# Gated delta-rule attention layer followed by a ternary-weight feed-forward layer

A Trainium2 kernel in raw Bass, and a series of changes to it. Each change is traced through the code, then its result is given.

The kernel walks over tiles of 128 rows, in the first phase alternating between the two batch entries, and gives each engine its own instruction stream. In the first phase `front` normalises a tile, projects it on the tensor engine, runs a four-tap convolution with SiLU and computes the gates, while `main` carries the chunked delta-rule state, the output projection and the residual. The result goes to `x2_dram`, and a second phase reads it back for the feed-forward layer with ternary weights. In that first phase eight PSUM banks are shared by named uses in the fixed order of `USES`, guarded by `filled` and `emptied` counters. Most other order comes from semaphores that count a fixed number of increments per tile, `PER_TILE` and `PER2`, and from the completion counts of the transfers.

## The inputs

The reference program's inputs, by name, type and shape:

~~~text
L0_attn_x: float32 [2, 4096, 512]
L0_attn_W_qkvz: float32 [512, 4096]
L0_attn_W_ba: float32 [512, 16]
L0_attn_conv_w: float32 [3072, 1, 4]
L0_attn_dt_bias: float32 [8]
L0_attn_A_log: float32 [8]
L0_attn_norm_weight: float32 [128]
L0_attn_W_out: float32 [1024, 512]
L0_ffn_weight: float32 [512, 512]
L0_ffn_ln_gamma: float32 [512]
L0_ffn_ln_beta: float32 [512]
~~~

## The kernel

This version passes the check below. Parts that the changes do not touch are left out, as marked.

~~~python
from contextlib import ExitStack
import numpy as np
import concourse.bass as bass
from concourse import mybir
F32 = mybir.dt.float32
F16 = mybir.dt.float16
BF16 = mybir.dt.bfloat16
ACT = mybir.ActivationFunctionType
ALU = mybir.AluOpType
AX = mybir.AxisListType
P = 128
C = 512
H = 8
D = 128
CH = 64
NCH = P // CH
NP = H // 2
NU = NCH * NP
KC = C // P
TAPS = 4
HALO = TAPS - 1
LEVELS = 6
NCONV = 3 * H
LN_EPS = 1e-5
L2_EPS = 1e-6
RMS_EPS = 1e-6
FFN_LN_EPS = 1e-3
FFN_EPS = 1e-5
QB = 128.0
GROUPS = ["k0", "k1", "q0", "q1", "v0", "v1", "z0", "z1"]
FIRST_TILE = {"q0": 0, "q1": 4, "k0": 8, "k1": 12, "v0": 16, "v1": 20, "z0": 24, "z1": 28}
USES = {
    0: ["xT", "k0", "gsum", "q0", "v0", "z0"],
    1: ["gates", "k1", "gmat", "q1", "ss_k", "v1", "ss_q", "z1"],
    2: ["hT0", "hT1", "y"],
    3: ["TLT1", "TLT2", "TLT3", "TLT4", "aw0", "aw1"],
    4: ["kT0", "scores0", "kS0", "dSodd0", "kS1", "dSodd1"],
    5: ["kT1", "scores1", "qS0", "qS1"],
    6: ["vT0", "ULU1", "ULU2", "ULU3", "ULU4", "ULU5", "dSeven0", "dSeven1"],
    7: ["vT1", "LT0", "LT1", "LT2", "LT3", "LT4", "LT5", "w0", "w1"],
}
BANK = {name: bank for bank, names in USES.items() for name in names}
PER_TILE = {
    "x_stats": 2, "x_eps": 1, "x_rstd": 1, "x_norm": 1, "halo_ready": 1, "border_kept": 1,
    "conv_step": 96, "tanh_ready": 8, "silu_ready": 6, "square_ready": 4,
    "gate_in": 2, "gate_exp": 2, "gate_ln": 1, "gate_g": 3, "g_rhs": 1,
    "gsum_ready": 1, "exp_ready": 2, "norm_pow": 1, "coef_ready": 7, "F_ready": 1,
    "A_ready": 2, "L_ready": 6, "U0_ready": 1, "Ubd_ready": 5,
    "o_square": 2, "o_var": 4, "o_rstd": 2, "o_scale": 2, "o_norm": 2,
    "y_stats": 2, "y_eps": 1, "y_rstd": 1, "x2_ready": 1,
    "f_stats": 2, "f_eps": 1, "f_rstd": 1, "f_norm": 1, "f_affine": 2, "f_max": 2,
}
NCONST = 4 * P + LEVELS * P + 3 * CH
# ... lines 54 to 64 left out
def build(nc, x, w_qkvz, w_ba, conv_w, dt_bias, a_log, norm_w, w_out, w_ffn, ln_g, ln_b, consts, out, x2_dram):
    B, T, _ = x.shape
    assert B == 2 and T % P == 0
    TILES = T // P
    N = B * TILES
    x_rows = x.rearrange("b t c -> (b t) c")
    out_rows = out.rearrange("b t c -> (b t) c")
    with ExitStack() as ctx:
        def sb(name, shape, dt=F32):
            return ctx.enter_context(nc.sbuf_tensor(name, shape, dt))
        def sem(name):
            return ctx.enter_context(nc.semaphore(name))
        bank = [ctx.enter_context(nc.psum_tensor(f"bank{i}", [P, 512], F32)) for i in range(8)]
# ... lines 78 to 130 left out
        vs = sb("vs", [P, NU, D])
        at = sb("at", [P, NU, CH])
        att = sb("att", [P, NU, 2 * CH])
        lbd = sb("lbd", [P, 2, NU, 2 * CH])
        pc = sb("pc", [P, NU, CH])
        pbd = sb("pbd", [P, NU, 2 * CH])
        tc_ = sb("tc", [P, NU, CH])
        uc = sb("uc", [P, NU, CH])
        ubd = sb("ubd", [P, NU, 2 * CH])
        S = sb("S", [P, B, H, D])
        ys = sb("ys", [P, NP, D])
        ws = sb("ws", [P, NP, D])
        qs = sb("qs", [P, NP, D])
        o = sb("o", [P, NP, D])
        oss = sb("oss", [P, NP])
        ov = sb("ov", [P, NP])
        orr = sb("orr", [P, NP])
        of = sb("of", [P, NP])
        on = o
        hT = sb("hT", [P, H, P])
        yst = sb("yst", [P, 6])
        ymv = sb("ymv", [P, 2])
        yve = sb("yve", [P, 1])
        yr = sb("yr", [P, 1])
        yn = sb("yn", [P, C])
        x2 = xs
        fn = yn
        fmx = sb("fmx", [P, 1])
        gmax = sb("gmax", [P, 1])
        ld = [sem(f"weights_loaded{k}") for k in range(3)]
        x_loaded = [sem(f"x_loaded{b}") for b in range(B)]
        x2_stored = [sem(f"x2_stored{b}") for b in range(B)]
        setup = {e: sem(f"setup_{e}") for e in ("dve", "act", "pool")}
        filled = [sem(f"bank{k}_filled") for k in range(8)]
        emptied = [sem(f"bank{k}_emptied") for k in range(8)]
        s = {name: sem(name) for name in PER_TILE}
        steps = {name: sem(f"steps_{name}") for name in ("SP", "DVE", "Pool")}
        def after(eng, name, n, k):
            if not (isinstance(n, int) and n * PER_TILE[name] + k == 0):
                eng.wait_ge(s[name], n * PER_TILE[name] + k)
        def after_all(eng, name, n):
            after(eng, name, n, PER_TILE[name])
        def stand_alone(eng):
            eng.sem_inc(steps[eng.engine.name], 1)
        def until_filled(eng, name, n):
            b = BANK[name]
            eng.wait_ge(filled[b], n * len(USES[b]) + USES[b].index(name) + 1)
        def until_free(eng, name, n):
            b = BANK[name]
            v = n * len(USES[b]) + USES[b].index(name)
            if not (isinstance(v, int) and v == 0):
                eng.wait_ge(emptied[b], v)
        def drained(eng, name, n):
            b = BANK[name]
            eng.wait_ge(emptied[b], n * len(USES[b]) + USES[b].index(name) + 1)
        def fill(name, ins):
            ins.then_inc(filled[BANK[name]], 1)
        def empty(name, ins):
            ins.then_inc(emptied[BANK[name]], 1)
        def rows(n_tile, b):
            return bass.ds(b * T + n_tile * P, P)
        def half(hp):
            return slice(hp * CH, (hp + 1) * CH)
        def over(ap, shape):
            return ap.unsqueeze(2).broadcast_to(shape)
# ... lines 196 to 207 left out
        def reuse(words):
            taken[0] += words
            return space[:, taken[0] - words:taken[0]]
# ... lines 211 to 221 left out
        y_scale = sb("y_scale", [P, 2])
        wf_loaded = sem("ffn_weight_loaded")
        x2_loaded = [sem(f"x2_loaded{b}") for b in range(2)]
        out_stored = [sem(f"out_stored{b}") for b in range(2)]
        setup2 = {e: sem(f"ffn_setup_{e}") for e in ("dve", "pool")}
        PER2 = {"a_stats": 2, "a_eps": 1, "a_rstd": 1, "a_norm": 1, "a_affine": 2, "a_clip": 1, "a_high": 1,
                "a_low": 1, "a_T": 1, "a_copy": 1, "b_y": 1, "b_stats": 2, "b_eps": 2, "b_rstd": 1, "b_scale": 1,
                "b_norm": 1, "b_out": 1}
        s2 = {name: sem(f"ffn_{name}") for name in PER2}
        def after2(eng, name, n, k=None):
            eng.wait_ge(s2[name], n * PER2[name] + (PER2[name] if k is None else k))
        def tiles_of2(run, prepare, finish):
            prepare(0, 0, True)
            if N > 2:
                with run.Fori(0, N // 2 - 1) as t:
                    prepare(t * 2 + 1, 1, False)
                    finish(t * 2, 0)
                    prepare(t * 2 + 2, 0, False)
                    finish(t * 2 + 1, 1)
            prepare(N - 1, 1, False)
            finish(N - 2, 0)
            finish(N - 1, 1)
        block = ctx.enter_context(nc.Block())
        @block.sync
        def _(sp):
            def load(n, t, b):
                if not (isinstance(t, int) and t == 0):
                    sp.wait_ge(x2_stored[b], t * 16)
                    stand_alone(sp)
                    sp.wait_ge(s["f_norm"], n - 1)
                stand_alone(sp)
                sp.dma_start(xs[:, b, :], x_rows[rows(t, b), :]).then_inc(x_loaded[b], 16)
            def store(n, t, b):
                after_all(sp, "x2_ready", n)
                stand_alone(sp)
                sp.dma_start(x2_dram[rows(t, b), :], x2[:, b, :]).then_inc(x2_stored[b], 16)
            sp.dma_start(cst[:, :], consts).then_inc(ld[0], 16)
            load(0, 0, 0)
            sp.dma_start(wba[:, :, :], w_ba.rearrange("(k p) n -> p k n", p=P)).then_inc(ld[0], 16)
            for hp in range(2):
                for c in range(NCH):
                    for src, dst in ((dt_bias, dtb), (a_log, neg_a)):
                        v = src.rearrange("(p h) -> h p", h=2)[hp:hp + 1, :].broadcast_to([CH, NP])
                        sp.dma_start(dst[half(hp), c, :], v, allow_slow_non_contiguous=True).then_inc(ld[0], 16)
            for k in range(KC):
                sp.dma_start(wq[:, k, :], w_qkvz[k * P:(k + 1) * P, :]).then_inc(ld[1], 16)
            sp.dma_start(cw[:, :, :], conv_w.rearrange("(s p) o k -> p s (o k)", p=P)).then_inc(ld[1], 16)
            sp.dma_start(nw[:, :], norm_w.rearrange("(p o) -> p o", o=1)).then_inc(ld[2], 16)
            sp.dma_start(wo[:, :, :], w_out.rearrange("(h p) n -> p h n", p=P)).then_inc(ld[2], 16)
            for src, dst in ((ln_g, gam), (ln_b, bet)):
                v = src.rearrange("(o c) -> o c", o=1).broadcast_to([P, C])
                sp.dma_start(dst[:, :], v).then_inc(ld[2], 16)
            if TILES > 1:
                with sp.Fori(0, TILES - 1) as t:
                    load(t * 2 + 1, t, 1)
                    store(t * 2, t, 0)
                    load(t * 2 + 2, t + 1, 0)
                    store(t * 2 + 1, t, 1)
            t = TILES - 1
            load(2 * t + 1, t, 1)
            store(2 * t, t, 0)
            store(2 * t + 1, t, 1)
            for b in range(B):
                sp.wait_ge(x2_stored[b], 16 * TILES)
            def prepare(n, b, first):
                if not first:
                    sp.wait_ge(s2["b_out"], n - 1)
                stand_alone(sp)
                sp.dma_start(xs[:, b, :], x2_dram[bass.ds(n * P, P), :]).then_inc(x2_loaded[b], 16)
            def finish(n, b):
                after2(sp, "b_out", n)
                stand_alone(sp)
                sp.dma_start(out_rows[bass.ds(n * P, P), :], res[:, b, :]).then_inc(out_stored[b], 16)
            after_all(sp, "f_max", N - 1)
            until_filled(sp, "y", N - 1)
            sp.dma_start(wf, w_ffn.rearrange("(k p) n -> p k n", p=P)).then_inc(wf_loaded, 16)
            tiles_of2(sp, prepare, finish)
            for b in range(2):
                sp.wait_ge(out_stored[b], 16 * (N // 2))
        @block.tensor
        def _(pe):
            def front(n, t, b):
                after_all(pe, "x_norm", n)
                until_free(pe, "xT", n)
                for k in range(KC):
                    mm = pe.transpose(bank[0][:, k * P:(k + 1) * P], xn[:, k * P:(k + 1) * P], ident)
                fill("xT", mm)
                yield
                drained(pe, "xT", n)
                until_free(pe, "gates", n)
                for c in range(NCH):
                    for k in range(KC):
                        for hp in range(2):
                            cols = wba[:, k, :].rearrange("q (p h s) -> q p h s", p=NP, h=2)[:, :, hp, :]
                            mm = pe.matmul(bank[1][half(hp), c * H:(c + 1) * H], xnT[:, k, c * CH:(c + 1) * CH], cols,
                                           start=(k == 0), stop=(k == KC - 1))
                fill("gates", mm)
                yield
                def lengths(name, sel):
                    after(pe, "square_ready", n, 2 * sel)
                    until_free(pe, name, n)
                    for c in range(NCH):
                        for p in range(NP):
                            mm = pe.matmul(bank[1][:, c * NP + p:c * NP + p + 1],
                                           sq[:, p // 2, c, 2 * (p % 2):2 * (p % 2) + 2, :],
                                           ones[:, :], start=True, stop=True)
                    fill(name, mm)
                for name in GROUPS:
                    if isinstance(n, int) and n == 0 and name == "k0":
                        pe.wait_ge(ld[1], 16 * (KC + 1))
                    until_free(pe, name, n)
                    for i in range(4):
                        sel, h = divmod(FIRST_TILE[name] + i, H)
                        col = h * 4 * D + sel * D
                        for k in range(KC):
                            mm = pe.matmul(bank[BANK[name]][:, i * P:(i + 1) * P], wq[:, k, col:col + D],
                                           xnT[:, k, :], start=(k == 0), stop=(k == KC - 1))
                        if i == 1:
                            yield
                    fill(name, mm)
                    if name == "v0":
                        lengths("ss_k", 1)
                    if name == "z0":
                        lengths("ss_q", 2)
                    yield
                    if name == "k1":
                        after_all(pe, "gate_g", n)
                        until_free(pe, "gsum", n)
                        for i, m in enumerate((tri_bd, ones_bd, head0, head1[:, :])):
                            mm = pe.matmul(bank[0][:, i * NU:(i + 1) * NU], m, g[:, :], start=True, stop=True)
                        fill("gsum", mm)
                        after_all(pe, "g_rhs", n)
                        until_free(pe, "gmat", n)
                        pe.matmul(bank[1][:, :], ones_bd, g_rhs[:, :, :], start=True, stop=False)
                        fill("gmat", pe.matmul(bank[1][:, :], ident_bf[:, :], neg_bf[:, :, :], start=False, stop=True))
                        yield
                yield
            def main(n, t, b, other):
                more = lambda: next(other, None)
                after(pe, "silu_ready", n, 6)
                for what, src in (("kT", qk[:, b, :, H:2 * H, :]), ("vT", vch[:, :, :, :])):
                    for c in range(NCH):
# ... lines 364 to 381 left out
                def units(name, lhs, rhs):
                    until_free(pe, name, n)
                    for u in range(NU):
                        mm = pe.matmul(bank[BANK[name]][:, u * CH:(u + 1) * CH], lhs[:, u, :], rhs(u),
                                       start=True, stop=True)
                    fill(name, mm)
# ... lines 388 to 390 left out
                for lev in range(1, LEVELS):
                    after(pe, "L_ready", n, lev + 1)
                    drained(pe, "LT0" if lev == 1 else f"TLT{lev - 1}", n)
                    units(f"LT{lev}", lbd[:, lev % 2], lambda u: tc_[:, u, :])
                    more()
                    drained(pe, f"LT{lev}", n)
                    after(pe, "Ubd_ready", n, lev)
                    if lev < LEVELS - 1:
# ... lines 399 to 401 left out
                for c in range(NCH):
                    if c > 0:
                        drained(pe, f"dSodd{c - 1}", n)
                    for name, first in ((f"kS{c}", H), (f"qS{c}", 0)):
                        until_free(pe, name, n)
# ... lines 407 to 414 left out
                    if c == 0:
                        drained(pe, "scores1", n)
                        after(pe, "Ubd_ready", n, LEVELS - 1)
                        drained(pe, f"ULU{LEVELS - 1}", n)
                    drained(pe, f"kS{c}", n)
                    until_free(pe, f"w{c}", n)
                    for p in range(NP):
# ... lines 422 to 424 left out
                    more()
                    drained(pe, f"w{c}", n)
                    drained(pe, f"kT{c}", n)
                    for hp, name in ((0, f"dSeven{c}"), (1, f"dSodd{c}")):
                        until_free(pe, name, n)
# ... lines 430 to 445 left out
                for _ in other:
                    pass
                drained(pe, "hT1", n)
                until_free(pe, "y", n)
                for h in range(H):
                    mm = pe.matmul(bank[2][:, :], hT[:, h, :], wo[:, h, :], start=(h == 0), stop=(h == H - 1))
                fill("y", mm)
            pe.wait_ge(ld[0], 16 * 10)
            pe.wait_ge(setup["dve"], 9)
            tiles_of(pe, front, main)
            def prepare(n, b, first):
                after2(pe, "a_high", n)
                after2(pe, "a_low", n)
                xt = bank[b][:, :].bitcast(F16)
                for i in range(2):
                    for k in range(KC):
                        mm = pe.transpose(xt[:, (i * KC + k) * P:(i * KC + k + 1) * P],
                                          xqh[:, i, k * P:(k + 1) * P], ident_h)
                mm.then_inc(s2["a_T"], 1)
            def finish(n, b):
                after2(pe, "a_copy", n)
                for i in range(2):
                    for k in range(KC):
                        mm = pe.matmul(bank[2 + b][:, :], xqT[:, b, i * KC + k, :], w_tern[:, k, :],
                                       start=(i == 0 and k == 0), stop=(i == 1 and k == KC - 1))
                mm.then_inc(s2["b_y"], 1)
# ... lines 472 to 474 left out
        def _(act):
            def tanh_of(name, n, b):
                i = GROUPS.index(name)
                if i >= 2:
                    after(act, "silu_ready", n, i - 1)
                if name[0] == "z":
                    until_filled(act, name, n)
# ... lines 482 to 486 left out
            def square_of(name, n, b):
                i = GROUPS.index(name)
                after(act, "silu_ready", n, i + 1)
                f = FIRST_TILE[name]
                if i >= 2:
                    until_filled(act, "ss_k", n)
                act.activation(sq[:, i % 2], qk[:, b, :, f:f + 4, :], ACT.Square).then_inc(s["square_ready"], 1)
            def front(n, t, b):
                until_filled(act, "xT", n)
                xT = act.activation(xnT[:, :, :], bank[0][:, :].rearrange("p (k t) -> p k t", k=KC), ACT.Copy)
                empty("xT", xT)
                yield
                yield
                after_all(act, "halo_ready", n)
                for i, name in enumerate(GROUPS):
                    yield
                    if name[0] != "z":
                        until_filled(act, name, n)
                        f = FIRST_TILE[name]
                        cp = act.activation(raw[:, f:f + 4, HALO:], bank[BANK[name]][:, :].rearrange(
                            "p (i t) -> p i t", i=4), ACT.Copy)
                        empty(name, cp)
                    if i >= 1:
                        tanh_of(GROUPS[i - 1], n, b)
                    if i >= 2 and i - 2 < 4:
                        square_of(GROUPS[i - 2], n, b)
                    if name == "k0":
                        after_all(act, "gate_in", n)
                        act.activation(e_sp[:, :], y_abs[:, :], ACT.Exp, scale=-1.0).then_inc(s["gate_exp"], 1)
                        act.activation(t_beta[:, :], ba[:, 0, :], ACT.Tanh, scale=0.5).then_inc(s["gate_exp"], 1)
                        after(act, "gate_exp", n, 1)
                        act.activation(l_sp[:, :], e_sp[:, :], ACT.Ln, bias=1.0).then_inc(s["gate_ln"], 1)
                    yield
                    if name == "k1":
                        yield
                    if name == "q0":
                        drained(act, "gsum", n)
                        act.activation(ex[:, b, :], gs[:, :], ACT.Exp).then_inc(s["exp_ready"], 1)
                        drained(act, "gmat", n)
                        act.activation(dec[:, :, :], dec[:, :, :], ACT.Exp).then_inc(s["exp_ready"], 1)
                tanh_of("z1", n, b)
                yield
            def main(n, t, b, other):
# ... lines 530 to 537 left out
                for lev in range(1, LEVELS):
                    until_filled(act, f"LT{lev}", n)
                    src = bank[7][:, :].rearrange("p (u i) -> p u i", u=NU)
                    act.activation(pc[:, :, :], src, ACT.Copy)
                    for hp in range(2):
                        cp = act.activation(pbd[half(hp), :, half(hp)], src[half(hp)], ACT.Copy)
                    empty(f"LT{lev}", cp)
                    more()
                    if lev < LEVELS - 1:
                        drained(act, f"ULU{lev}", n)
                        for hp in range(2):
                            cp = act.activation(ubd[half(hp), :, half(hp)], uc[half(hp), :, :], ACT.Copy)
                        cp.then_inc(s["Ubd_ready"], 1)
                    more()
                for c in range(NCH):
                    until_filled(act, f"qS{c}", n)
                    after(act, "o_square", n, c)
                    for p in range(NP):
                        u = c * NP + p
                        cp = act.activation(qs[:, p, :], bank[5][:, p * D:(p + 1) * D], ACT.Copy,
                                            scale=ex[:, b, u:u + 1])
                    empty(f"qS{c}", cp)
                    more()
                    until_filled(act, f"w{c}", n)
                    cp = act.activation(ws[:, :, :], bank[7][:, :].rearrange("p (q d) -> p q d", q=NP), ACT.Copy)
                    empty(f"w{c}", cp)
                    more()
                    drained(act, f"aw{c}", n)
                    for p in range(NP):
                        last = act.activation(qs[:, p, :], o[:, p, :], ACT.Square, accum_out=oss[:, p:p + 1])
                    last.then_inc(s["o_square"], 1)
                    more()
                    more()
                for _ in other:
                    pass
            act.wait_ge(ld[0], 16 * 10)
            act.activation(neg_a[:, :, :], neg_a[:, :, :], ACT.Exp).then_inc(setup["act"], 1)
            act.wait_ge(setup["dve"], 9)
            tiles_of(act, front, main)
            def prepare(n, b, first):
                after2(act, "a_clip", n)
                act.activation(xqh[:, 0, :], xc, ACT.Copy).then_inc(s2["a_high"], 1)
                after2(act, "a_T", n)
                act.activation(xqT[:, b].rearrange("p k t -> p (k t)"), bank[b][:, :].bitcast(F16), ACT.Copy).then_inc(
                    s2["a_copy"], 1)
            def finish(n, b):
                pass
# ... lines 585 to 587 left out
        def _(dve):
            def silu_of(name, n, b):
# ... lines 590 to 595 left out
                else:
                    src = cv[:, i % 2].rearrange("p c i t -> p c (i t)")
                    t1 = th[:, i % 2].rearrange("p (c x) -> p c x", c=NCH)
                    dst = vch[:, :, f - 2 * H:f - 2 * H + 4, :] if name[0] == "v" else qk[:, b, :, f:f + 4, :]
                    dst = dst.rearrange("p c i t -> p c (i t)")
                mul = dve.scalar_tensor_tensor(out=dst, in0=t1, scalar=1.0, in1=src, op0=ALU.add, op1=ALU.mult)
                if name[0] == "z":
                    empty(name, mul)
                else:
                    mul.then_inc(s["silu_ready"], 1)
            def front(n, t, b):
                dve.wait_ge(x_loaded[b], t * 16 + 16)
                dve.bn_stats(xst[:, :], xs[:, b, :]).then_inc(s["x_stats"], 1)
                after(dve, "x_stats", n, 1)
                stand_alone(dve)
                dve.bn_aggr(xmv[:, :], xst[:, :]).then_inc(s["x_stats"], 1)
                after(dve, "x_stats", n, 2)
                dve.tensor_scalar(xve[:, :], xmv[:, 1:2], LN_EPS, None, ALU.add).then_inc(s["x_eps"], 1)
                after_all(dve, "x_rstd", n)
                dve.tensor_scalar(xn[:, :], xs[:, b, :], xmv[:, 0:1], xr[:, 0:1], ALU.subtract, ALU.mult).then_inc(
                    s["x_norm"], 1)
                yield
                until_filled(dve, "gates", n)
                src = bank[1][:, 0:NCH * H].rearrange("q (u s) -> q s u", s=2)
                cp = dve.tensor_copy(ba[:, :, :], src)
                empty("gates", cp)
                drained(dve, "gates", n)
                dve.tensor_tensor(y_dt[:, :], ba[:, 1, :], dtb[:, :, :].rearrange("q c p -> q (c p)"), ALU.add).then_inc(
                    s["gate_in"], 1)
                after(dve, "gate_in", n, 1)
                dve.scalar_tensor_tensor(out=y_abs[:, :], in0=y_dt[:, :], scalar=-1.0, in1=y_dt[:, :], op0=ALU.mult,
                                         op1=ALU.max).then_inc(s["gate_in"], 1)
                yield
                for i, name in enumerate(GROUPS):
                    yield
                    if name[0] != "z":
                        drained(dve, name, n)
                        after(dve, "silu_ready", n, max(i - 1, 0))
                        f = FIRST_TILE[name]
                        for tap in range(TAPS):
                            for j in range(4):
                                c4 = cv[:, i % 2, :, j, :]
                                src = raw[:, f + j, tap:tap + P].rearrange("p (c t) -> p c t", c=NCH)
                                w1 = cw[:, f + j, tap:tap + 1]
                                if tap == 0:
                                    op = dve.tensor_scalar(c4, src, w1, None, ALU.mult)
                                else:
                                    after(dve, "conv_step", n, 16 * i + 4 * tap + j - 3)
                                    op = dve.scalar_tensor_tensor(out=c4, in0=src, scalar=w1, in1=c4,
                                                                  op0=ALU.mult, op1=ALU.add)
                                op.then_inc(s["conv_step"], 1)
                    for kind, at_group, us in (("ss_k", "v0", slice(NU, 2 * NU)), ("ss_q", "z0", slice(0, NU))):
# ... lines 648 to 655 left out
                    if name == "k0":
                        after_all(dve, "gate_ln", n)
                        dve.scalar_tensor_tensor(out=sp[:, :], in0=y_dt[:, :], scalar=0.0, in1=l_sp[:, :],
                                                 op0=ALU.max, op1=ALU.add).then_inc(s["gate_g"], 1)
                        after(dve, "gate_exp", n, 2)
                        dve.tensor_scalar(beta[:, :], t_beta[:, :], 1.0, 0.5, ALU.add, ALU.mult).then_inc(s["gate_g"], 1)
# ... lines 662 to 673 left out
                silu_of("z1", n, b)
                drained(dve, "ss_q", n)
                cf = coef[:, b]
                dve.reciprocal(rk2[:, :], sse[:, NU:]).then_inc(s["coef_ready"], 1)
# ... lines 678 to 690 left out
            def main(n, t, b, other):
# ... lines 692 to 720 left out
                for lev in range(1, LEVELS):
                    more()
                    src6 = bank[6][:, :].rearrange("p (u i) -> p u i", u=NU)
                    if lev < LEVELS - 1:
                        until_filled(dve, f"TLT{lev}", n)
                        src3 = bank[3][:, :].rearrange("p (u i) -> p u i", u=NU)
                        drained(dve, "LT0" if lev == 1 else f"TLT{lev - 1}", n)
                        op = dve.tensor_tensor(tc_[:, :, :], tc_[:, :, :], src3, ALU.subtract)
                        empty(f"TLT{lev}", op)
# ... lines 730 to 732 left out
                        else:
                            drained(dve, f"ULU{lev - 1}", n)
                        op = dve.tensor_tensor(uc[:, :, :], uc[:, :, :], src6, ALU.subtract)
                    else:
                        until_filled(dve, f"ULU{lev}", n)
                        drained(dve, f"ULU{lev - 1}", n)
                        for hp in range(2):
                            op = dve.tensor_tensor(ubd[half(hp), :, half(hp)], uc[half(hp), :, :], src6[half(hp)],
# ... lines 741 to 743 left out
                for c in range(NCH):
                    us = slice(c * NP, (c + 1) * NP)
                    until_filled(dve, f"kS{c}", n)
                    if c == 0:
                        drained(dve, "vT1", n)
                    for p in range(NP):
                        u = c * NP + p
# ... lines 751 to 767 left out
                    until_filled(dve, f"aw{c}", n)
                    drained(dve, f"qS{c}", n)
                    op = dve.tensor_tensor(o[:, :, :], qs[:, :, :], bank[3][:, :].rearrange("p (q d) -> p q d", q=NP),
                                           ALU.add)
                    empty(f"aw{c}", op)
                    more()
                    after(dve, "o_square", n, c + 1)
                    dve.tensor_tensor(ov[:, :], oss[:, :], cf[:, 5, us], ALU.mult).then_inc(s["o_var"], 1)
                    after(dve, "o_var", n, 2 * c + 1)
                    dve.tensor_scalar(ov[:, :], ov[:, :], RMS_EPS, None, ALU.add).then_inc(s["o_var"], 1)
                    after(dve, "o_rstd", n, c + 1)
                    dve.tensor_tensor(of[:, :], orr[:, :], cf[:, 4, us], ALU.mult).then_inc(s["o_scale"], 1)
                    after(dve, "o_scale", n, c + 1)
                    drained(dve, f"aw{c}", n)
                    dve.tensor_tensor(on[:, :, :], o[:, :, :], over(of[:, :], [P, NP, D]), ALU.mult).then_inc(s["o_norm"], 1)
                    more()
                    if c == 0:
                        drained(dve, "z1", n)
                    until_filled(dve, f"hT{c}", n)
                    op = dve.tensor_tensor(hT[:, :, c * CH:(c + 1) * CH],
                                           bank[2][:, :].rearrange("p (h t) -> p h t", h=H),
                                           zg[:, b, :, c * CH:(c + 1) * CH], ALU.mult)
                    empty(f"hT{c}", op)
                for _ in other:
                    pass
                until_filled(dve, "y", n)
                dve.bn_stats(yst[:, :], bank[2][:, :]).then_inc(s["y_stats"], 1)
                after(dve, "y_stats", n, 1)
                stand_alone(dve)
                dve.bn_aggr(ymv[:, :], yst[:, :]).then_inc(s["y_stats"], 1)
                after(dve, "y_stats", n, 2)
                dve.tensor_scalar(yve[:, :], ymv[:, 1:2], LN_EPS, None, ALU.add).then_inc(s["y_eps"], 1)
                after_all(dve, "y_rstd", n)
                op = dve.tensor_scalar(yn[:, :], bank[2][:, :], ymv[:, 0:1], yr[:, 0:1], ALU.subtract, ALU.mult)
                empty("y", op)
                drained(dve, "y", n)
                dve.tensor_tensor(x2[:, b, :], xs[:, b, :], yn[:, :], ALU.add).then_inc(s["x2_ready"], 1)
                after_all(dve, "x2_ready", n)
                dve.bn_stats(yst[:, :], x2[:, b, :]).then_inc(s["f_stats"], 1)
                after(dve, "f_stats", n, 1)
                stand_alone(dve)
                dve.bn_aggr(ymv[:, :], yst[:, :]).then_inc(s["f_stats"], 1)
                after(dve, "f_stats", n, 2)
                dve.tensor_scalar(yve[:, :], ymv[:, 1:2], 1 + FFN_LN_EPS, LN_EPS * FFN_LN_EPS, ALU.mult, ALU.add).then_inc(
                    s["f_eps"], 1)
                after_all(dve, "f_rstd", n)
                dve.tensor_scalar(fn[:, :], x2[:, b, :], ymv[:, 0:1], yr[:, 0:1], ALU.subtract, ALU.mult).then_inc(
                    s["f_norm"], 1)
                after_all(dve, "f_affine", n)
                dve.tensor_reduce(yve[:, :], fn[:, :], AX.X, ALU.max, apply_absolute_value=True).then_inc(s["f_max"], 1)
                after(dve, "f_max", n, 1)
                dve.tensor_tensor(fmx[:, :], fmx[:, :], yve[:, :], ALU.max).then_inc(s["f_max"], 1)
                after_all(dve, "f_max", n)
            dve.memset(S[:, :, :, :], 0.0).then_inc(setup["dve"], 1)
            dve.memset(att[:, :, :], 0.0).then_inc(setup["dve"], 1)
# ... lines 823 to 825 left out
            dve.memset(fmx[:, :], 0.0).then_inc(setup["dve"], 1)
            dve.wait_ge(ld[0], 16 * 10)
            dve.tensor_scalar(head1[:, :], head0, -1.0, 1.0, ALU.mult, ALU.add).then_inc(setup["dve"], 1)
            dve.tensor_copy(ident_bf[:, :], ident)
# ... lines 830 to 832 left out
            dve.tensor_scalar(neg_a[:, :, :], neg_a[:, :, :], -1.0, None, ALU.mult).then_inc(setup["dve"], 1)
            dve.wait_ge(ld[1], 16 * (KC + 1))
            dve.wait_ge(ld[2], 16 * 4)
            dve.tensor_scalar(wo[:, :, :], wo[:, :, :], nw[:, 0:1], 0.5, ALU.mult, ALU.mult).then_inc(setup["dve"], 1)
            dve.wait_ge(setup["dve"], 9)
            dve.wait_ge(setup["pool"], 2)
            tiles_of(dve, front, main)
            def step(ins):
                ins.then_inc(setup2["dve"], 1)
                steps2[0] += 1
                dve.wait_ge(setup2["dve"], steps2[0])
# ... lines 844 to 850 left out
            step(dve.tensor_scalar(w_neg, wf, thr[:, 1:2], None, ALU.is_lt))
            dve.tensor_copy(ident_h, ident)
            step(dve.tensor_tensor(w_tern, w_pos, w_neg, ALU.subtract))
            dve.wait_ge(setup2["pool"], 2)
            step(dve.reciprocal(inv_g[:, :], gmax[:, :]))
            dve.tensor_scalar(gam[:, :], gam[:, :], inv_g[:, 0:1], QB, ALU.mult, ALU.mult)
            dve.tensor_scalar(bet[:, :], bet[:, :], inv_g[:, 0:1], QB, ALU.mult, ALU.mult)
            step(dve.tensor_scalar(y_scale[:, 0:1], wmean[:, :], gmax[:, 0:1], 1.0 / (QB * C * C), ALU.mult, ALU.mult))
            step(dve.tensor_tensor(y_scale[:, 1:2], y_scale[:, 0:1], y_scale[:, 0:1], ALU.mult))
            step(dve.tensor_scalar(thr[:, 0:1], thr[:, 1:2], 1.0, None, ALU.mult))
            def prepare(n, b, first):
                dve.wait_ge(x2_loaded[b], (n - b) * 8 + 16)
                dve.bn_stats(xst[:, :], xs[:, b, :]).then_inc(s2["a_stats"], 1)
                after2(dve, "a_stats", n, 1)
                stand_alone(dve)
                dve.bn_aggr(xmv[:, :], xst[:, :]).then_inc(s2["a_stats"], 1)
                after2(dve, "a_stats", n, 2)
                dve.tensor_scalar(xve[:, :], xmv[:, 1:2], 1 + FFN_LN_EPS, LN_EPS * FFN_LN_EPS, ALU.mult, ALU.add).then_inc(
                    s2["a_eps"], 1)
                after2(dve, "a_rstd", n)
                dve.tensor_scalar(xn[:, :], xs[:, b, :], xmv[:, 0:1], xr[:, 0:1], ALU.subtract, ALU.mult).then_inc(
                    s2["a_norm"], 1)
                after2(dve, "a_affine", n)
                if not first:
                    after2(dve, "a_T", n - 1)
                dve.tensor_scalar(xc, fn[:, :], QB - FFN_EPS, -(QB - FFN_EPS), ALU.min, ALU.max).then_inc(
                    s2["a_clip"], 1)
                after2(dve, "a_clip", n)
                after2(dve, "a_high", n)
                dve.tensor_tensor(xqh[:, 1, :], xc, xqh[:, 0, :], ALU.subtract).then_inc(s2["a_low"], 1)
            def finish(n, b):
                after2(dve, "b_y", n)
                dve.bn_stats(yst[:, :], bank[2 + b][:, :]).then_inc(s2["b_stats"], 1)
                after2(dve, "b_stats", n, 1)
                stand_alone(dve)
                dve.bn_aggr(ymv[:, :], yst[:, :]).then_inc(s2["b_stats"], 1)
                after2(dve, "b_stats", n, 2)
                dve.tensor_tensor(yve[:, :], ymv[:, 1:2], y_scale[:, 1:2], ALU.mult).then_inc(s2["b_eps"], 1)
                after2(dve, "b_eps", n, 1)
                dve.tensor_scalar(yve[:, :], yve[:, :], LN_EPS, None, ALU.add).then_inc(s2["b_eps"], 1)
                after2(dve, "b_rstd", n)
                dve.tensor_tensor(yve[:, :], yr[:, :], y_scale[:, 0:1], ALU.mult).then_inc(s2["b_scale"], 1)
                after2(dve, "b_scale", n)
                dve.tensor_scalar(yn[:, :], bank[2 + b][:, :], ymv[:, 0:1], yve[:, 0:1], ALU.subtract, ALU.mult).then_inc(
                    s2["b_norm"], 1)
                after2(dve, "b_norm", n)
                dve.wait_ge(out_stored[b], (n - b) * 8)
                dve.tensor_tensor(res[:, b, :], xs[:, b, :], yn[:, :], ALU.add).then_inc(s2["b_out"], 1)
            tiles_of2(dve, prepare, finish)
        @block.gpsimd
        def _(pool):
            def front(n, t, b):
                after_all(pool, "x_eps", n)
                pool.tensor_tensor(xr[:, :], xve[:, :], half_neg[:, 0:1], ALU.pow).then_inc(s["x_rstd"], 1)
                stand_alone(pool)
                pool.tensor_copy(raw[:, :, 0:HALO], border[:, b]).then_inc(s["halo_ready"], 1)
                yield
                yield
                for name in GROUPS:
                    yield
                    yield
                    if name == "k1":
                        yield
                    if name == "k0":
                        after_all(pool, "gate_g", n)
                        pool.tensor_tensor(g_rhs[:, :, :], over(g[:, :], [P, NU, CH]),
                                           tri_c.unsqueeze(1).broadcast_to([P, NU, CH]), ALU.mult).then_inc(s["g_rhs"], 1)
                after_all(pool, "conv_step", n)
                stand_alone(pool)
                pool.tensor_copy(border[:, b], raw[:, :, P:P + HALO]).then_inc(s["border_kept"], 1)
                drained(pool, "ss_q", n)
                pool.tensor_tensor(pw[:, :], sse[:, :], half_neg[:, :], ALU.pow).then_inc(s["norm_pow"], 1)
                after(pool, "coef_ready", n, 2)
                after(pool, "exp_ready", n, 2)
                pool.tensor_tensor(Fm[:, :, :], dec[:, :, :], over(coef[:, b, 0, :], [P, NU, CH]), ALU.mult).then_inc(
                    s["F_ready"], 1)
                yield
            def main(n, t, b, other):
                more = lambda: next(other, None)
                def level(lev):
                    if lev >= 2:
                        until_filled(pool, f"LT{lev - 2}", n)
                    if lev == 2:
# ... lines 934 to 978 left out
            after_all(pool, "f_max", N - 1)
            pool.partition_all_reduce(gmax[:, :], fmx[:, :], P, bass.bass_isa.ReduceOp.max).then_inc(setup2["pool"], 1)
            def prepare(n, b, first):
                after2(pool, "a_eps", n)
                pool.tensor_tensor(xr[:, :], xve[:, :], half_neg[:, 0:1], ALU.pow).then_inc(s2["a_rstd"], 1)
                after2(pool, "a_norm", n)
                pool.tensor_tensor(fn[:, :], xn[:, :], gam[:, :], ALU.mult).then_inc(s2["a_affine"], 1)
                after2(pool, "a_affine", n, 1)
                pool.tensor_tensor(fn[:, :], fn[:, :], bet[:, :], ALU.add).then_inc(s2["a_affine"], 1)
            def finish(n, b):
                after2(pool, "b_eps", n)
                pool.tensor_tensor(yr[:, :], yve[:, :], half_neg[:, 0:1], ALU.pow).then_inc(s2["b_rstd"], 1)
            pool.wait_ge(setup2["dve"], 9)
            tiles_of2(pool, prepare, finish)
INPUTS = ["L0_attn_x", "L0_attn_W_qkvz", "L0_attn_W_ba", "L0_attn_conv_w", "L0_attn_dt_bias", "L0_attn_A_log",
          "L0_attn_norm_weight", "L0_attn_W_out", "L0_ffn_weight", "L0_ffn_ln_gamma", "L0_ffn_ln_beta"]
def kernel(**inputs):
# ... lines 996 to 999 left out
    for name in INPUTS:
        a = np.ascontiguousarray(inputs[name])
        arrays[f"in_{name}"] = a
        args.append(nc.dram_tensor(f"in_{name}", a.shape, F32, kind="ExternalInput").ap())
    consts = shape_constants()
    arrays["in_consts"] = consts
    args.append(nc.dram_tensor("in_consts", consts.shape, F32, kind="ExternalInput").ap())
    shape = inputs["L0_attn_x"].shape
    args.append(nc.dram_tensor("out_0", shape, F32, kind="ExternalOutput").ap())
    args.append(nc.dram_tensor("x_after_attention", (shape[0] * shape[1], shape[2]), F32).ap())
# ... lines 1010 to 1013 left out
~~~

## The check

Each version is built for the chip and then run in the instruction-level simulator with its race detector on. The run must end, and the outputs must be finite and agree with the reference within bounds. A version can fail by a data race (a PSUM bank conflict among them), a semaphore race, a deadlock, NaN or inf, wrong values, a read of memory that it has not written, or a refusal by the build. The simulator fills memory that was never written with NaN and refuses most reads of bytes that still belong to an earlier tile.

## Change 1, to the kernel above

~~~diff
--- before.py
+++ after.py
@@ -164,14 +164,13 @@
         filled = [sem(f"bank{k}_filled") for k in range(8)]
         emptied = [sem(f"bank{k}_emptied") for k in range(8)]
         s = {name: sem(name) for name in PER_TILE}
-        steps = {name: sem(f"steps_{name}") for name in ("SP", "DVE", "Pool")}
         def after(eng, name, n, k):
             if not (isinstance(n, int) and n * PER_TILE[name] + k == 0):
                 eng.wait_ge(s[name], n * PER_TILE[name] + k)
         def after_all(eng, name, n):
             after(eng, name, n, PER_TILE[name])
         def stand_alone(eng):
-            eng.sem_inc(steps[eng.engine.name], 1)
+            eng.wait_ge(ld[0], 16)
         def until_filled(eng, name, n):
             b = BANK[name]
             eng.wait_ge(filled[b], n * len(USES[b]) + USES[b].index(name) + 1)
@@ -247,16 +246,13 @@
             def load(n, t, b):
                 if not (isinstance(t, int) and t == 0):
                     sp.wait_ge(x2_stored[b], t * 16)
-                    stand_alone(sp)
                     sp.wait_ge(s["f_norm"], n - 1)
-                stand_alone(sp)
                 sp.dma_start(xs[:, b, :], x_rows[rows(t, b), :]).then_inc(x_loaded[b], 16)
             def store(n, t, b):
                 after_all(sp, "x2_ready", n)
-                stand_alone(sp)
                 sp.dma_start(x2_dram[rows(t, b), :], x2[:, b, :]).then_inc(x2_stored[b], 16)
+            load(0, 0, 0)
             sp.dma_start(cst[:, :], consts).then_inc(ld[0], 16)
-            load(0, 0, 0)
             sp.dma_start(wba[:, :, :], w_ba.rearrange("(k p) n -> p k n", p=P)).then_inc(ld[0], 16)
             for hp in range(2):
                 for c in range(NCH):
@@ -286,7 +282,6 @@
             def prepare(n, b, first):
                 if not first:
                     sp.wait_ge(s2["b_out"], n - 1)
-                stand_alone(sp)
                 sp.dma_start(xs[:, b, :], x2_dram[bass.ds(n * P, P), :]).then_inc(x2_loaded[b], 16)
             def finish(n, b):
                 after2(sp, "b_out", n)
~~~

The change makes `stand_alone` wait for `ld[0]` to reach 16 instead of incrementing a `steps` semaphore, drops its calls from `load`, `store` and the SP `prepare`, and issues `load(0, 0, 0)` before the `cst` transfer. Two things are to be checked: whether every remaining `ld[0]` wait can be satisfied where it stands, and whether each `xs` load still follows the last accesses to the `xs` half it overwrites.

Ten SP transfers raise `ld[0]`: `cst`, `wba` and 2 x 2 x 2 = 8 copies into `dtb` and `neg_a`, 160 in all. In the new order `load(0, 0, 0)` has the integer `t` 0 and skips both of its waits, so nothing holds back the ten issues. The calls that remain on DVE run after `dve.wait_ge(ld[0], 16 * 10)`. Those on Pool follow `after_all(pool, "x_eps", n)`, which DVE raises after that wait, and SP's `finish` stands behind all ten issues. Each threshold of 16 is reached.

Half `b` held tile n - 2 before load n. `f_norm` rises once per tile, so n - 1 includes the last DVE read of that half, and `x2_stored[b]` at `t * 16` covers its t stores. The first two `prepare` loads follow the final `f_max` and both full store counts; later ones wait for `b_out` at n - 1, the residual add of tile n - 2. The Trainium skill's DMA page puts such waits on the issuing sequencer before dispatch, so each load follows the accesses it must.

Verdict: it passes the check.

Result: the version passed the check.

## Change 2, on top of change 1

~~~diff
--- before.py
+++ after.py
@@ -285,7 +285,6 @@
                 sp.dma_start(xs[:, b, :], x2_dram[bass.ds(n * P, P), :]).then_inc(x2_loaded[b], 16)
             def finish(n, b):
                 after2(sp, "b_out", n)
-                stand_alone(sp)
                 sp.dma_start(out_rows[bass.ds(n * P, P), :], res[:, b, :]).then_inc(out_stored[b], 16)
             after_all(sp, "f_max", N - 1)
             until_filled(sp, "y", N - 1)
@@ -602,7 +601,6 @@
                 dve.wait_ge(x_loaded[b], t * 16 + 16)
                 dve.bn_stats(xst[:, :], xs[:, b, :]).then_inc(s["x_stats"], 1)
                 after(dve, "x_stats", n, 1)
-                stand_alone(dve)
                 dve.bn_aggr(xmv[:, :], xst[:, :]).then_inc(s["x_stats"], 1)
                 after(dve, "x_stats", n, 2)
                 dve.tensor_scalar(xve[:, :], xmv[:, 1:2], LN_EPS, None, ALU.add).then_inc(s["x_eps"], 1)
@@ -788,7 +786,6 @@
                 until_filled(dve, "y", n)
                 dve.bn_stats(yst[:, :], bank[2][:, :]).then_inc(s["y_stats"], 1)
                 after(dve, "y_stats", n, 1)
-                stand_alone(dve)
                 dve.bn_aggr(ymv[:, :], yst[:, :]).then_inc(s["y_stats"], 1)
                 after(dve, "y_stats", n, 2)
                 dve.tensor_scalar(yve[:, :], ymv[:, 1:2], LN_EPS, None, ALU.add).then_inc(s["y_eps"], 1)
@@ -800,7 +797,6 @@
                 after_all(dve, "x2_ready", n)
                 dve.bn_stats(yst[:, :], x2[:, b, :]).then_inc(s["f_stats"], 1)
                 after(dve, "f_stats", n, 1)
-                stand_alone(dve)
                 dve.bn_aggr(ymv[:, :], yst[:, :]).then_inc(s["f_stats"], 1)
                 after(dve, "f_stats", n, 2)
                 dve.tensor_scalar(yve[:, :], ymv[:, 1:2], 1 + FFN_LN_EPS, LN_EPS * FFN_LN_EPS, ALU.mult, ALU.add).then_inc(
@@ -857,7 +853,6 @@
                 dve.wait_ge(x2_loaded[b], (n - b) * 8 + 16)
                 dve.bn_stats(xst[:, :], xs[:, b, :]).then_inc(s2["a_stats"], 1)
                 after2(dve, "a_stats", n, 1)
-                stand_alone(dve)
                 dve.bn_aggr(xmv[:, :], xst[:, :]).then_inc(s2["a_stats"], 1)
                 after2(dve, "a_stats", n, 2)
                 dve.tensor_scalar(xve[:, :], xmv[:, 1:2], 1 + FFN_LN_EPS, LN_EPS * FFN_LN_EPS, ALU.mult, ALU.add).then_inc(
@@ -877,7 +872,6 @@
                 after2(dve, "b_y", n)
                 dve.bn_stats(yst[:, :], bank[2 + b][:, :]).then_inc(s2["b_stats"], 1)
                 after2(dve, "b_stats", n, 1)
-                stand_alone(dve)
                 dve.bn_aggr(ymv[:, :], yst[:, :]).then_inc(s2["b_stats"], 1)
                 after2(dve, "b_stats", n, 2)
                 dve.tensor_tensor(yve[:, :], ymv[:, 1:2], y_scale[:, 1:2], ALU.mult).then_inc(s2["b_eps"], 1)
@@ -897,7 +891,6 @@
             def front(n, t, b):
                 after_all(pool, "x_eps", n)
                 pool.tensor_tensor(xr[:, :], xve[:, :], half_neg[:, 0:1], ALU.pow).then_inc(s["x_rstd"], 1)
-                stand_alone(pool)
                 pool.tensor_copy(raw[:, :, 0:HALO], border[:, b]).then_inc(s["halo_ready"], 1)
                 yield
                 yield
@@ -911,7 +904,6 @@
                         pool.tensor_tensor(g_rhs[:, :, :], over(g[:, :], [P, NU, CH]),
                                            tri_c.unsqueeze(1).broadcast_to([P, NU, CH]), ALU.mult).then_inc(s["g_rhs"], 1)
                 after_all(pool, "conv_step", n)
-                stand_alone(pool)
                 pool.tensor_copy(border[:, b], raw[:, :, P:P + HALO]).then_inc(s["border_kept"], 1)
                 drained(pool, "ss_q", n)
                 pool.tensor_tensor(pw[:, :], sse[:, :], half_neg[:, :], ALU.pow).then_inc(s["norm_pow"], 1)
~~~

The change deletes the remaining `stand_alone` calls: in the SP `finish`, before every `bn_aggr` on the Vector engine, and before the two `border` copies on Pool. Two things are to be checked: whether each `bn_aggr` starts only after its `bn_stats` has written `xst` or `yst`, and whether the Pool copies between `raw` and `border` stay ordered against each other and the convolution's reads.

Each `bn_stats` raises its own counter by one, and the next line waits for it. `after(dve, "x_stats", n, 1)` needs 2n + 1, and earlier tiles left 2n. `y_stats`, `f_stats`, `a_stats` and `b_stats` also have 2 per tile and their own wait for the first. The deleted call waited for `ld[0]` at 16, which DVE had passed with `dve.wait_ge(ld[0], 16 * 10)`. All five `bn_aggr` therefore read finished statistics.

Pool's copy into `raw[:, :, 0:HALO]` raises `halo_ready`; ACT waits for it before refilling `raw`, and DVE's convolution waits for ACT's copies. The 6 x 4 x 4 = 96 convolution instructions raise `conv_step`, and Pool waits for all of them before rewriting `border[:, b]`. That write follows both the halo copy and the taps.

Both Pool copies stay within their partitions. The Trainium skill's GPSIMD page gives each core the same 16 partitions in every instruction and starts its next share when the last is finished, so the next tile's `halo_ready` also means that the `border` copy is complete.

Verdict: it passes the check.

Result: the version passed the check.

## Change 3, to the kernel above

This one passes the check and is taken as given; a later change starts from it.

~~~diff
--- before.py
+++ after.py
@@ -247,7 +247,6 @@
             def load(n, t, b):
                 if not (isinstance(t, int) and t == 0):
                     sp.wait_ge(x2_stored[b], t * 16)
-                    stand_alone(sp)
                     sp.wait_ge(s["f_norm"], n - 1)
                 stand_alone(sp)
                 sp.dma_start(xs[:, b, :], x_rows[rows(t, b), :]).then_inc(x_loaded[b], 16)
~~~

## Change 4, on top of change 3

~~~diff
--- before.py
+++ after.py
@@ -164,14 +164,13 @@
         filled = [sem(f"bank{k}_filled") for k in range(8)]
         emptied = [sem(f"bank{k}_emptied") for k in range(8)]
         s = {name: sem(name) for name in PER_TILE}
-        steps = {name: sem(f"steps_{name}") for name in ("SP", "DVE", "Pool")}
         def after(eng, name, n, k):
             if not (isinstance(n, int) and n * PER_TILE[name] + k == 0):
                 eng.wait_ge(s[name], n * PER_TILE[name] + k)
         def after_all(eng, name, n):
             after(eng, name, n, PER_TILE[name])
         def stand_alone(eng):
-            eng.sem_inc(steps[eng.engine.name], 1)
+            eng.wait_ge(ld[0], 16)
         def until_filled(eng, name, n):
             b = BANK[name]
             eng.wait_ge(filled[b], n * len(USES[b]) + USES[b].index(name) + 1)
~~~

The change removes the `steps` semaphores and makes `stand_alone` wait for `ld[0]` to reach 16, leaving all its calls where they are. Two things are to be checked: whether the `cst` transfer that raises `ld[0]` is issued before SP first waits on it in `load(0, 0, 0)`, and whether the waits on DVE and Pool are well defined while several transfers increment `ld[0]`.

SP's first instruction is `sp.dma_start(cst[:, :], consts).then_inc(ld[0], 16)`, with no wait ahead of it. `load(0, 0, 0)` comes next; its `t` is the integer 0, so its only wait is the new one for `ld[0]` at 16. The `wba` transfer and the eight copies into `dtb` and `neg_a` are issued after that load. At the wait only `cst` can have raised the counter, so 16 means that all of `cst` has landed. The transfer completes by itself, SP goes on, and the other nine follow.

The counter then climbs to 10 x 16 = 160, and `wait_ge` accepts any larger value. DVE executes `dve.wait_ge(ld[0], 16 * 10)` before `tiles_of(dve, front, main)`, so its calls in `front`, `main`, `prepare` and `finish` find 160. Pool's two calls in `front` follow `after_all(pool, "x_eps", n)`, and DVE raises `x_eps` only past that same wait. No partial count of several transfers is ever used to tell which one landed, and every threshold after SP's first wait, those of SP's later calls included, is already met.

Verdict: it passes the check.

Result: the version passed the check.

## Change 5, on top of change 4

~~~diff
--- before.py
+++ after.py
@@ -605,7 +605,6 @@
                 dve.wait_ge(x_loaded[b], t * 16 + 16)
                 dve.bn_stats(xst[:, :], xs[:, b, :]).then_inc(s["x_stats"], 1)
                 after(dve, "x_stats", n, 1)
-                stand_alone(dve)
                 dve.bn_aggr(xmv[:, :], xst[:, :]).then_inc(s["x_stats"], 1)
                 after(dve, "x_stats", n, 2)
                 dve.tensor_scalar(xve[:, :], xmv[:, 1:2], LN_EPS, None, ALU.add).then_inc(s["x_eps"], 1)
@@ -628,7 +627,6 @@
                     yield
                     if name[0] != "z":
                         drained(dve, name, n)
-                        after(dve, "silu_ready", n, max(i - 1, 0))
                         f = FIRST_TILE[name]
                         for tap in range(TAPS):
                             for j in range(4):
@@ -791,7 +789,6 @@
                 until_filled(dve, "y", n)
                 dve.bn_stats(yst[:, :], bank[2][:, :]).then_inc(s["y_stats"], 1)
                 after(dve, "y_stats", n, 1)
-                stand_alone(dve)
                 dve.bn_aggr(ymv[:, :], yst[:, :]).then_inc(s["y_stats"], 1)
                 after(dve, "y_stats", n, 2)
                 dve.tensor_scalar(yve[:, :], ymv[:, 1:2], LN_EPS, None, ALU.add).then_inc(s["y_eps"], 1)
~~~

The change removes the `stand_alone` calls before `bn_aggr` in the `x_stats` and `y_stats` sequences, and the `silu_ready` wait before each group's convolution on the Vector engine. Two things are to be checked: whether `cv[:, i % 2]` is overwritten only after `tanh_of` and `silu_of` of its previous group have read it, and whether each `bn_aggr` starts only after `bn_stats` has written `xst` or `yst`.

`cv` has two slots, and group i writes `cv[:, i % 2]`. `k1` is group 1 and `q1` is group 3, so both use slot 1. `silu_of` reads that slot as `in1=src` and raises `silu_ready`. For `q1` the deleted wait asked for 6n + 2, the products of `k0` and `k1`. DVE waited there for its own increments, so the `k1` product stands earlier in its queue.

What still precedes the tap-0 write of `q1` is `drained(dve, name, n)`, raised by ACT's copy into `raw`. ACT issues `tanh_of("k1")` before that copy. Its latest `silu_ready` wait by then is in `square_of("k0")`, for 6n + 1; `square_of("k1")` comes after the copy. The `k1` product's read of `cv` is therefore covered by no wait when `q1` writes the slot. The Trainium skill's VectorE page says that the drain between two instructions is not a data-visibility fence and that a next instruction that is not held starts earlier, so the place in the queue does not stand in for the deleted wait.

At the other place, `after(dve, "x_stats", n, 1)` and `after(dve, "y_stats", n, 1)` still need 2n + 1, which `bn_stats` raises, so both `bn_aggr` are ordered. The unordered write to `cv` is a data race.

Verdict: it fails with a data race.

Result: the version failed with a data race.

~~~text
RaceCondition: Single-core race (core 0)
WRITE(cv) without proper synchronization with prior op READ(cv) which is DVE instruction #74, but this WRITE is only synchronized with DVE instructions through #69.
Prior Instruction I-3296 : DVE TensorScalarPtr wait:S[tanh_ready]>=2 out=[dt.float32@qk_set+768:[[4096, 128], [1024, 2], [1, 256]]] in=[dt.float32@th_set+512:[[1024, 128], [1, 512]], 1, dt.float32@cv_set+512:[[1024, 128], [1, 512]]] op0=AluOpType.add reverse0=False op1=AluOpType.mult reverse1=False apply_transpose=False is_tensor_scalar_addr=False is_scalar_tensor_tensor=True is_tensor_tensor_scan=False negate_second_output=False  update:S[silu_ready]++1
[cut]
~~~
